# A change to a kernel

A Trainium2 kernel in raw Bass. Each change is traced through the code before it is run; then its result is given, and at the end why.

## The inputs

The reference program's inputs, by name, type and shape:

~~~text
L0_attn_x: float32 [4, 2048, 256]
L0_attn_Wq: float32 [256, 256]
L0_attn_Wk: float32 [256, 256]
L0_attn_Wv: float32 [256, 256]
L0_attn_Wo: float32 [256, 256]
L0_attn_bo: float32 [256]
L0_ffn_w1: float32 [8, 256, 128]
L0_ffn_b1: float32 [8, 128]
L0_ffn_w2: float32 [8, 128, 256]
L0_ffn_b2: float32 [8, 256]
L0_ffn_centroids: float32 [8, 256]
L0_ffn_w_route: float32 [8, 256]
~~~

## The kernel

This version passes the check below. Parts that the changes do not touch are left out, as marked.

~~~python
import math
from collections import namedtuple
from contextlib import ExitStack
import concourse.bass as bass
from concourse import mybir
F32 = mybir.dt.float32
BF16 = mybir.dt.bfloat16
F32R = mybir.dt.float32r
I32 = mybir.dt.int32
ALU = mybir.AluOpType
ACT = mybir.ActivationFunctionType
AX = mybir.AxisListType
P = 128
B, N, D = 4, 2048, 256
H, HD = 16, 16
E, F = 8, 128
CH = 512
NC = N // CH
NCH = B * NC
TT = CH // P
KD = D // P
JH = 4
NG = H // JH
NKB = N // P
R = 3
# ... lines 26 to 28 left out
SIDES = 2
PAIRS = JH // SIDES
ROWS = P // SIDES
# ... lines 32 to 34 left out
AHEAD = 5
GROUPS = B * NG
KEPT = 83968
Engines = namedtuple("Engines", "sync tensor scalar gpsimd vector")
Opening = namedtuple("Opening", "prepare_pe prepare_act prepare_pool prepare_dve route_turned route_read att_highs att_lows x_and_bias "
                                "projected with_input statistics roots norm turned spread routed scores_read scored_back gate scored exped first_product")
def done(n):
    return n + 1 + LEAD
def two_before(n):
    return n - 1 + LEAD
def wait_alone(eng, semaphore, value, passed):
    eng.wait_ge(semaphore, value)
    eng.sem_inc(passed, 1)
def where(eng, flag, value):
    return eng.If(eng.value_load(flag[0:1, 0:1], min_val=0, max_val=1) == value)
def layer_kernel(nc, x, wqkv, wo, bo, w1, b1, w2, b2, lowest, cent, wr, cos, sin, tri, causal, head_mask, ident, out):
    ctx = ExitStack()
    with ctx:
        def sb(name, shape, dt=F32):
            return ctx.enter_context(nc.sbuf_tensor(name, shape, dt))
# ... lines 55 to 61 stand in the diff
        last = nc.sbuf_usable_end // 32 * 32
        sb("kept", [P, (KEPT + 64) // 4])
        kept = Area(nc, first, first + KEPT)
        ident_sb = kept("ident_sb", [P, P])
        load_const(nc, ctx, sb, sem, ident, ident_sb)
        bounded = kept("bounded", [1, 1], I32)
        projection = kept.offset
        weights = ExpertWeights(kept, sem)
        weights.inputs(kept)
        chunks = ChunkInputs(Area(nc, weights.inputs_at, first + KEPT), [sem(f"c_att_loaded{u}") for u in range(2)], x,
                             att_dram)
        attend(nc, ctx, Area(nc, projection, first + KEPT), Area(nc, first + KEPT + 64, last), x, wqkv, cos, sin,
               head_mask, tri, causal, ident_sb, bank, bounded, parts_dram, v_dram, att_dram, chunks,
               Area(nc, chunks.end, first + KEPT), weights, (wo, bo, w1, b1, w2, b2, lowest, cent, wr), out)
class Area:
    def __init__(self, nc, offset, end):
        self.nc, self.offset, self.end = nc, offset, end
    def __call__(self, name, shape, dt=F32):
        t = self.nc.alloc_sbuf_tensor_at(name, shape, dt, offset=self.offset)
        self.offset += (4 * math.prod(shape[1:]) + 31) // 32 * 32
        assert self.offset <= self.end, (name, self.offset, self.end)
        return t
def load_const(nc, ctx, sb, sem, ident, ident_sb):
    loaded = sem("ident_loaded")
    with nc.Block() as block:
        @block.sync
        def _(sp):
            sp.dma_start(ident_sb[:], ident).then_inc(loaded, 16)
            sp.wait_ge(loaded, 16)
class Heads:
# ... lines 92 to 99 stand in the diff
        self.x_sb = [sb(f"c_x_sb{u}", [P, TT, D]) for u in range(2)]
        self.loaded, self.x, self.att_dram, self.end = loaded, x, att_dram, sb.offset
    def load(self, sp, n, u):
        sp.dma_start(self.att_sb[u][:], self.att_dram[bass.ds(n, 1)].rearrange("o (k p) t -> p (o k) t", p=P))\
          .then_inc(self.loaded[u], 16)
        sp.dma_start(self.x_sb[u][:], self.x[bass.ds(n * CH, CH), :].rearrange("(t p) d -> p t d", p=P))\
          .then_inc(self.loaded[u], 16)
LOADS = 2 * SIDES * R + 1
def qk_loads(heads, parts_dram, b, g, t=(slice(0, N), slice(0, N))):
    for to, picked, q in ((heads.q, QPART, 0), (heads.k, KPART, 1)):
        for side in range(SIDES):
            for r, part in enumerate(picked):
                row = side * ROWS + r * HD
                by_head = parts_dram[part, q, bass.ds(b, 1)].rearrange("o (d g j s) t -> s d (o g) j t", g=NG, j=PAIRS, s=SIDES)
                if t[q] is not None:
                    yield (to[row:row + HD, :, t[q]].bitcast(F32),
                           by_head[side, :, bass.ds(g, 1), :, t[q]].rearrange("d o j t -> d (o j) t"))
def load_heads(sp, heads, parts_dram, v_dram, b, g, loaded, queries=slice(0, NC), keys=slice(0, NC)):
    tokens = [None if chunks is None else slice(chunks.start * CH, chunks.stop * CH) for chunks in (queries, keys)]
# ... lines 119 to 127 stand in the diff
        self.bo_sb = sb("c_bo", [P, TT, D])
        self.w1_sb = [sb(f"c_w1{i}", [P, KD, E, F], F32R) for i in range(2)]
        self.b1_sb = sb("c_b1", [P, E])
        self.w2_sb = [sb(f"c_w2{i}", [P, E, D], F32R) for i in range(2)]
        self.b2_in = sb("c_b2_in", [3 * E, D])
        self.lowest_sb = sb("c_lowest", [3 * E, 1])
        self.b2_high = sb("c_b2_high", [3 * E, D], F32R)
        self.b2_sb = sb("c_b2", [3 * E, D], F32R)
        self.cent_sb = sb("c_cent", [E, D])
        self.cent_sq = sb("c_cent_sq", [E, D])
        self.cent_n = sb("c_cent_n", [E, 1])
        self.cent_s = sb("c_cent_s", [E, 1])
        self.cent_half = sb("c_cent_half", [E, 1])
        self.wr_sb = sb("c_wr", [E, D])
        self.loaded = sem("c_weights_loaded")
# ... lines 143 to 153 left out
    def load(self, sp, wo, bo, w1, b1, w2, b2, lowest, cent, wr):
# ... lines 155 to 161 left out
        for to, source in transfers:
            sp.dma_start(to, source).then_inc(self.loaded, 16)
        self.count = len(transfers)
    def highs(self, nc, dve):
# ... lines 166 to 169 left out
        dve.wait_ge(self.loaded, 16 * self.count)
# ... lines 171 to 192 left out
class Part:
    def __init__(self, c, kb, at, off, width):
        self.c, self.kb = c, kb
        self.columns, self.queries = slice(at, at + width), slice(off, off + width)
        self.tokens = slice(c * CH + off, c * CH + off + width)
        self.keys = slice(kb * P, (kb + 1) * P)
class Step:
    def __init__(self, g, *parts):
        self.g, self.parts = g, parts
        self.masked = [p.columns.start // P for p in parts if p.kb >= p.c * TT]
def step_order():
    order = []
    def full(c):
        return [Step(g, Part(c, kb, 0, 0, CH)) for kb in range(c * TT)]
# ... lines 207 to 212 left out
    def alternate(diagonal, blocks):
        for i, block in enumerate(blocks):
# ... lines 215 to 232 left out
UNITS = 8
# ... lines 234 to 238 left out
LATER = NCH - AHEAD
# ... lines 240 to 257 left out
def attend(nc, ctx, kept, area, x, wqkv, cos, sin, head_mask, tri, causal, ident_sb, bank, bounded, parts_dram, v_dram,
# ... lines 259 to 264 left out
    sums = area("b_sums", [P, CH // (2 * HD)])
# ... lines 266 to 277 left out
    f_mv = area("f_mv", [P, TT, 2])
    f_var = area("f_var", [P, TT])
    f_rstd = area("f_rstd", [P, TT])
    minus_half = area("f_minus_half", [P, TT])
    qkv_loaded = [sem(f"b_qkv_loaded{u}") for u in range(2)]
    over_first = Area(nc, area.offset, area.end)
    over_both = Area(nc, area.offset, area.end)
    groups = [Heads(area, qkv_loaded[0], 0)]
    over_first.end = area.offset
    over_probs, over_heads = Area(nc, area.offset, area.end), None
    PB = 8
    probs = [area(f"b_probs{i}", [P, 2, CH]) for i in range(PB)]
    over_probs.end = area.offset
    top = Area(nc, area.end - 4 * (2 * PAIRS * N + NKB * JH * 2 * HD), area.end)
    assert area.offset <= top.offset
# ... lines 293 to 299 stand in the diff
    over_both.end = over_probs.end
    opens, experts_run, experts_out_stored = experts(nc, ctx, chunks, weights, ident_sb, bank, out,
                             {"between": between, "kept": behind_chunks, "first": over_first,
                              "probs": Area(nc, over_probs.offset, over_probs.end),
                              "second": Area(nc, over_heads.offset, over_heads.end)})
    unbounded_run = attend_unbounded(nc, ctx, causal, ident_sb, bank, parts_dram, v_dram, att_dram, groups[1], chunks,
                                     over_both)
    homes = (kept, over_probs)
    x_sb = [homes[u](f"a_x{u}", [P, TT, D]) for u in range(2)]
    xn = [homes[u](f"a_xn{u}", [P, TT, D]) for u in range(2)]
    xnT = [[homes[u](f"a_xnT{u}{i}", [P, KD, CH], F32R) for i in range(2)] for u in range(2)]
    over_w_in = Area(nc, over_probs.offset, over_probs.end)
    w_in = over_probs("a_w_in", [P, KD, 3 * D])
    gram = over_probs("a_gram", [P, NT, KD * P])
    head_sb = over_probs("a_head_mask", [P, D])
    homes = (kept, over_heads)
    cosed = [homes[q](f"a_cosed{q}", [P, KD, CH]) for q in range(2)]
    sined = [homes[q](f"a_sined{q}", [P, KD, CH]) for q in range(2)]
# ... lines 318 to 324 stand in the diff
    gram_step = sem("a_gram_step")
    limits_turned = sem("a_limits_turned")
    weights_loaded = sem("a_weights_loaded")
    angles_loaded = [sem(f"a_angles_loaded{c}") for c in range(NC)]
    x_loaded = [sem(f"a_x_loaded{u}") for u in range(2)]
    consts_set = sem("a_consts_set")
    ln_step = sem("a_ln_step")
    var_ready = sem("a_var_ready")
    std_ready = sem("a_std_ready")
    factors_ready = sem("a_factors_ready")
    shift_ready = sem("a_shift_ready")
    xn_ready = sem("a_xn_ready")
    xnT_summed = sem("a_xnT_summed")
    xnT_high_ready = sem("a_xnT_high_ready")
    xnT_ready = sem("a_xnT_ready")
# ... lines 340 to 350 left out
    v_stored = [sem(f"a_v_stored{u}") for u in range(2)]
# ... lines 352 to 358 left out
    unit_read = sem("f_unit_read")
# ... lines 360 to 378 left out
    for n, step in enumerate(steps):
        for part in step.parts:
            first_of.setdefault((step.g, part.c), n)
            last_of[step.g, part.c] = n
    finished = sorted(last_of, key=last_of.get)
    finished_at = {last_of[chunk]: z for z, chunk in enumerate(finished)}
    group_end = [max(last_of[g, c] for c in range(NC)) for g in range(GROUPS)]
# ... lines 386 to 390 left out
    for n, step in enumerate(steps):
        for part in step.parts:
            chunk = step.g, part.c
# ... lines 394 to 401 left out
        return bank[:, 2 * (r % 3):2 * (r % 3) + 2, :]
    def scores_slot(m):
        return slot(ring_at[True, m])
    def unit_slot(j):
        return slot(ring_at[False, j])
    def batch_and_chunk(n):
        return n // NC, n % NC
    def all_out(sp, at):
        for stored in experts_out_stored:
            sp.wait_ge(stored, 16 * ((at + NCH) // 2 + 1))
    with nc.Block() as block:
        @block.sync
        def _(sp):
            def load_x(n, to, loaded):
# ... lines 416 to 423 stand in the diff
                    sp.dma_start(parts_dram[i, q, b, :, c * CH:(c + 1) * CH].rearrange("(k p) t -> p k t", p=P),
                                 pair[:, i].bitcast(F32)).then_inc(stored, 16)
            def load_angles(c):
                for to, source in ((cos_sb, cos), (sin_sb, sin)):
                    sp.dma_start(to[:, c * CH:(c + 1) * CH], source[:, c * CH:(c + 1) * CH]).then_inc(angles_loaded[c], 16)
            load_x(0, x_sb[0], x_loaded[0])
            sp.dma_start(w_in[:], wqkv.rearrange("(k p) n -> p k n", p=P)).then_inc(weights_loaded, 16)
            load_x(1, x_sb[1], x_loaded[1])
            load_angles(0)
            sp.dma_start(head_sb[:], head_mask).then_inc(head_loaded, 16)
            load_angles(1)
            sp.wait_ge(xn_ready, 1 + LEAD)
            load_x(2, x_sb[0], x_loaded[0])
            load_angles(2)
            load_angles(3)
            sp.dma_start(tri_sb[:], tri).then_inc(tri_loaded, 16)
            def all_stored(n):
                for u in range(2):
                    count = (n - u + 2) // 2
                    sp.wait_ge(parts_stored[u], 16 * STORES * (count + 1))
                    sp.wait_ge(v_stored[u], 16 * (count + 1))
            for n in range(AHEAD):
                u = n % 2
                for later in ((n + 3, n + 4) if n == 0 else (n + 4,)):
                    if later < AHEAD:
                        sp.wait_ge(xn_ready, done(later - 2))
                        load_x(later, x_sb[later % 2], x_loaded[later % 2])
                if n + 3 == AHEAD:
                    sp.wait_ge(xn_ready, done(AHEAD - 1))
                    load_x(AHEAD, x_sb[0], f_x_loaded)
                if n == 4:
                    all_stored(3)
                    load_heads(sp, groups[0], parts_dram, v_dram, 0, 0, groups[0].loaded, slice(3, 4), slice(2, 4))
                sp.wait_ge(v_ready, done(n))
                store_v(n, v_sb[u], v_stored[u])
# ... lines 459 to 461 left out
                if n == 2:
                    all_stored(1)
                    load_heads(sp, groups[0], parts_dram, v_dram, 0, 0, first_loaded, slice(0, 2), slice(0, 2))
                if n == 3:
                    all_stored(2)
                    load_heads(sp, groups[0], parts_dram, v_dram, 0, 0, second_loaded, slice(2, 3), None)
            def load_later(i):
                sp.wait_ge(f_xn_ready, i)
                load_x(AHEAD + i, x_sb[0], f_x_loaded)
            load_later(1)
            all_stored(AHEAD - 1)
            load_heads(sp, groups[1], parts_dram, v_dram, 0, 1, groups[1].loaded)
            def store_chunk(z):
                g, c = finished[z]
                sp.wait_ge(o_ready, z + 1)
                for j in range(JH):
                    row = (g % NG * JH + j) * HD
                    sp.dma_start(att_dram[g // NG * NC + c, row:row + HD, :],
                                 o_norm[z % 2][j * 2 * HD:j * 2 * HD + HD, :]).then_inc(o_stored[z % 2], 16)
            def load_group(g):
                sp.wait_ge(steps_summed, group_end[g - 2] + 1)
                if g % NG == 0:
                    projected = g + NC - AHEAD
# ... lines 485 to 487 left out
                load_heads(sp, groups[g % 2], parts_dram, v_dram, g // NG, g % NG, groups[g % 2].loaded)
            for n in range(len(steps)):
                g, at = place(n)
                if at == 4 and g == GROUPS - 2:
                    sp.wait_ge(weights.low_ready, 1)
                    for k in range(2):
                        sp.wait_ge(o_stored[k], 16 * JH * (NC * NG // 2))
                    for n in range(2):
                        chunks.load(sp, n, n)
                if at == 5 and g >= 1:
                    store_chunk(NC * g - 1)
# ... lines 499 to 505 left out
                if at == 13:
                    store_chunk(NC * g)
                if at == 18 and g < LATER:
                    sp.wait_ge(f_part_low, 2 * g + 1)
                    store_parts(AHEAD + g, 0, parts[0][0], f_parts_stored[0])
                if at == 22:
                    store_chunk(NC * g + 1)
                if at == 28:
                    store_chunk(NC * g + 2)
                if at == 29 and g + 2 < LATER:
                    load_later(g + 2)
                if at == 31 and g < LATER:
                    sp.wait_ge(unit_read, (g + 1) * UNITS)
                    store_v(AHEAD + g, v_sb[0], f_v_stored)
                if at == 33 and g < LATER:
                    sp.wait_ge(f_part_low, 2 * g + 2)
                    store_parts(AHEAD + g, 1, parts[0][1], f_parts_stored[1])
            store_chunk(len(finished) - 1)
            for k in range(2):
                sp.wait_ge(o_stored[k], 16 * JH * len(finished) // 2)
# ... lines 526 to 534 left out
        def _(pe):
# ... lines 536 to 564 left out
            for n in range(AHEAD):
                u = n % 2
                pe.wait_ge(xnT_ready, done(n))
                for t in range(NT):
# ... lines 569 to 575 left out
                    if t == KD - 1 and n + 1 < AHEAD:
# ... lines 577 to 583 left out
            def slot_free(r):
                if r >= 3:
# ... lines 586 to 588 left out
                    else:
                        pe.wait_ge(unit_read, j + 1)
                elif r >= 1:
                    pe.wait_ge((rot_ready[0], k_read)[r - 1], AHEAD + 1)
            def scores(m):
                n, pair = m // 2, m % PAIRS
                g, parts = steps[n].g, steps[n].parts
                c, kb = parts[0].c, parts[0].kb
                if g == 0 and pair == 0:
# ... lines 598 to 601 left out
                    if c == 2 and kb == c * TT:
# ... lines 603 to 606 left out
                for part in parts:
                    for side in range(SIDES):
                        of = slice(side * ROWS, side * ROWS + R * HD)
                        mm = pe.matmul(scores_slot(m)[:, side, part.columns], k_sb[g % 2][of, pair, part.keys],
                                       q_sb[g % 2][of, pair, part.tokens], start=True, stop=True)
                mm.then_inc(scores_summed, 1)
            def outputs(n):
                g, parts = steps[n].g, steps[n].parts
                if steps[n].masked:
                    pe.wait_ge(probs_masked, masks_by[n + 1])
                else:
                    pe.wait_ge(probs_ready, 2 * n + 2)
                for i, part in enumerate(parts):
                    chunk = g, part.c
                    if first_of[chunk] == n:
                        if freed_by[chunk]:
                            pe.wait_ge(o_copied, freed_by[chunk])
                        else:
                            pe.wait_ge(v_ready, done(AHEAD - 1))
                            if half[chunk] == 1:
                                pe.wait_ge(gram_step, 5)
# ... lines 628 to 634 stand in the diff
                if kind == ROUTE:
                    opens.route_turned(pe, to[:, 0, :])
                elif kind in (P0A, P0B):
                    opens.projected(pe, 0, 0, kind - P0A, to[:, 0, :])
                elif kind == T0:
                    opens.turned(pe, 0, 0, to)
                elif kind == ROUTED0:
                    opens.routed(pe, 0, 0, to[:, 0, :])
                elif kind == BACK0:
                    opens.scored_back(pe, 0, to[:, 0, :])
                elif kind in (P1A, P1B):
                    opens.projected(pe, 1, 1, kind - P1A, to[:, 0, :])
                else:
                    opens.turned(pe, 1, 1, to)
            def unit(j):
                i, kind = j // UNITS, j % UNITS
# ... lines 651 to 655 left out
                if kind < Q:
                    pe.wait_ge(f_xn_ready, i + 1)
                    for t in range(TT):
                        mm = pe.transpose(to[:, 0, t * P:(t + 1) * P], xn[0][:, t, kind * P:(kind + 1) * P], ident_sb[:])
                elif kind < V:
                    pe.wait_ge(unit_read, i * UNITS + Q)
                    mm = qk_column(to[:, 0, :], kind - Q, 0)
                else:
                    for t in range(2):
                        mm = v_rows(to[:, 0, t * D:(t + 1) * D], 2 * (kind - V) + t, 0)
# ... lines 666 to 670 left out
            pe.wait_ge(v_ready, done(AHEAD - 1))
# ... lines 672 to 698 left out
        def _(act):
# ... lines 700 to 707 left out
            def normed(n, u):
                act.wait_ge(factors_ready, n + 1)
                act.wait_ge(xn_ready, done(n) - 1)
                for t in range(TT):
                    ins = nc.scalar.activation(shift[:, t], mv[:, t, 0:1], ACT.Copy, scale=rstd[:, 1, t:t + 1])
                ins.then_inc(shift_ready, 1)
                act.wait_ge(shift_ready, n + 1)
                act.wait_ge(xnT_summed, two_before(n))
                for t in range(TT):
                    ins = nc.scalar.activation(xn[u][:, t], x_sb[u][:, t], ACT.Identity, bias=shift[:, t],
                                               scale=rstd[:, 0, t:t + 1])
                ins.then_inc(xn_ready, 1)
            def turned(n, u):
                act.wait_ge(xnT_summed, done(n))
                nc.scalar.copy(xnT[u][0][:], bank[:, 0:KD, :]).then_inc(xnT_high_ready, 1)
            def high(n, u, q):
                act.wait_ge(rot_ready[q], n + 2)
                nc.scalar.copy(parts[u][q][:, 0], rot[u][q][:]).then_inc(part_high, 1)
            def q_high(n, u):
                act.wait_ge(parts_stored[u], 16 * STORES * (n // 2 + 1))
                high(n, u, 0)
            act.wait_ge(consts_set, 4)
            spread(0)
            normed(0, 0)
            spread(1)
            turned(0, 0)
            normed(1, 1)
            spread(2)
            turned(1, 1)
            q_high(0, 0)
            for n in range(AHEAD):
                u = n % 2
                if n + 2 < AHEAD:
                    normed(n + 2, u)
# ... lines 742 to 749 stand in the diff
                    spread(n + 3)
                if n + 2 < AHEAD:
                    turned(n + 2, u)
# ... lines 753 to 758 stand in the diff
                    act.wait_ge(steps_summed, (m - PB) // 2 + 1)
                nc.scalar.activation(probs[m % PB][:], scores_slot(m), ACT.Exp, scale=1.0 / HD).then_inc(probs_ready, 1)
                if m % 2 == 1 and place(m // 2) == (GROUPS - 1, 16):
                    opens.exped(act, 0)
                    opens.prepare_act(act)
            act.wait_ge(steps_summed, len(steps))
            experts_run.scalar(act, 0)
            act.wait_ge(gram_step, 8)
            with where(act, bounded, 0):
                unbounded_run.scalar(act)
                experts_run.scalar(act, NCH)
        @block.gpsimd
        def _(pool):
            nc.gpsimd.memset(eps[:], 1e-5).then_inc(consts_set, 1)
            nc.gpsimd.memset(minus_half[:], -0.5).then_inc(consts_set, 1)
# ... lines 774 to 780 stand in the diff
                pool.wait_ge(part_high, n * 2 + q + 1)
                nc.gpsimd.tensor_tensor(parts[u][q][:, 1], rot[u][q][:], parts[u][q][:, 0].bitcast(F32),
                                        ALU.subtract).then_inc(part_low, 1)
            def k_rotated(n, u):
                pool.wait_ge(k_read, n + 2)
                nc.gpsimd.tensor_tensor(rot[u][1][:, 0], cosed[1][:, 0], sined[1][:, 1], ALU.subtract)
                nc.gpsimd.tensor_tensor(rot[u][1][:, 1], cosed[1][:, 1], sined[1][:, 0], ALU.add).then_inc(rot_ready[1], 1)
            pool.wait_ge(weights_loaded, 16)
            nc.gpsimd.tensor_copy(w[0][:], w_in[:]).then_inc(w_high_ready, 1)
            low(0, 0, 0)
            k_rotated(0, 0)
            for n in range(AHEAD):
                u = n % 2
                low(n, u, 1)
                if n + 1 < AHEAD:
                    low(n + 1, 1 - u, 0)
                    k_rotated(n + 1, 1 - u)
            def root(i):
                pool.wait_ge(f_var_ready, i + 1)
                pool.wait_ge(consts_set, 4)
                nc.gpsimd.tensor_tensor(f_rstd[:], f_var[:], minus_half[:], ALU.pow).then_inc(f_rstd_ready, 1)
            def rotated(i, q):
                pool.wait_ge(unit_read, i * UNITS + (K, V)[q])
                if i + q == 0:
                    pool.wait_ge(part_low, done(AHEAD - 1) * 2)
# ... lines 806 to 810 left out
                if i == 0:
                    pool.wait_ge(parts_stored[0], 16 * STORES * ((AHEAD + 1) // 2 + 1))
# ... lines 813 to 820 left out
            def masks(n):
                for m in (2 * n, 2 * n + 1):
                    pool.wait_ge(probs_ready, m + 1)
                    blocks = probs[m % PB][:].rearrange("p s (b q) -> p s b q", q=P)
                    first, last = steps[n].masked[0], steps[n].masked[-1]
                    of = blocks[:, :, first:last + 1:max(last - first, 1), :]
                    nc.gpsimd.tensor_tensor(of, of, tri_sb[:].unsqueeze(2).to_broadcast([P, 2, len(steps[n].masked), P]),
# ... lines 828 to 862 left out
        def _(dve):
# ... lines 864 to 866 left out
            def statistics(n, u):
                dve.wait_ge(x_loaded[u], 16 * (n // 2 + 1))
                for t in range(TT):
                    ins = nc.vector.bn_stats(stats[:, t], x_sb[u][:, t])
                ins.then_inc(ln_step, 1)
                dve.wait_ge(ln_step, n + 1)
                dve.wait_ge(shift_ready, n)
                for t in range(TT):
                    ins = nc.vector.bn_aggr(mv[:, t], stats[:, t])
                ins.then_inc(var_ready, 1)
# ... lines 877 to 884 left out
            def rotate(n, u, q):
                def table(of_angles):
                    c = n % NC
                    return of_angles[:, c * CH:(c + 1) * CH].unsqueeze(1).to_broadcast([P, KD, CH])
                dve.wait_ge(qk_summed, n * 2 + q + 1)
                if q == 0 and n < NC:
# ... lines 891 to 918 left out
            for n in range(AHEAD):
                u = n % 2
                if n + 2 < AHEAD:
# ... lines 922 to 924 left out
                if n + 1 < AHEAD:
                    lows(n + 1, 1 - u)
                if n + 2 < AHEAD:
# ... lines 928 to 930 left out
            def bound():
# ... lines 932 to 938 left out
                nc.vector.tensor_scalar(largest[:, 0:1], within[:, 0:1], (SCORE_BOUND * HD / D) ** 2, None, ALU.is_le)\
# ... lines 940 to 942 left out
            def later_statistics(i):
                dve.wait_ge(f_x_loaded, 16 * (i + 1))
                for t in range(TT):
                    ins = nc.vector.bn_stats(f_stats[:, t], x_sb[0][:, t])
                ins.then_inc(f_ln_step, 1)
                dve.wait_ge(f_ln_step, 2 * i + 1)
                for t in range(TT):
                    ins = nc.vector.bn_aggr(f_mv[:, t], f_stats[:, t])
                ins.then_inc(f_ln_step, 1)
                dve.wait_ge(f_ln_step, 2 * i + 2)
                nc.vector.tensor_scalar(f_var[:], f_mv[:, :, 1], 1e-5, None, ALU.add).then_inc(f_var_ready, 1)
            def later_normed(i):
                dve.wait_ge(f_rstd_ready, i + 1)
                if i == 0:
                    dve.wait_ge(xnT_summed, done(AHEAD - 1))
                else:
                    dve.wait_ge(unit_summed, (i - 1) * UNITS + Q)
                for t in range(TT):
                    ins = nc.vector.tensor_scalar(xn[0][:, t], x_sb[0][:, t], f_mv[:, t, 0:1], f_rstd[:, t:t + 1],
                                                  ALU.subtract, ALU.mult)
                ins.then_inc(f_xn_ready, 1)
            def opening_unit(kind, of):
                if kind == ROUTE:
                    opens.route_read(dve, of[:, 0, :], unit_read)
                elif kind in (P0A, P0B):
                    opens.with_input(dve, 0, 0, kind - P0A, of[:, 0, :], unit_read)
                elif kind == T0:
                    opens.spread(dve, 0, 0, of, unit_read, LATER * UNITS + T0 + 1)
                elif kind == ROUTED0:
                    opens.scores_read(dve, 0, of[:, 0, :], unit_read)
                elif kind == BACK0:
                    opens.gate(dve, 0, 0, 2, of[:, 0, :])
                    opens.scored(dve, 0, unit_read)
                elif kind in (P1A, P1B):
                    opens.with_input(dve, 1, 1, kind - P1A, of[:, 0, :], unit_read)
                else:
                    opens.spread(dve, 1, 1, of, unit_read, LATER * UNITS + T1 + 1)
            def opening(i, at):
# ... lines 981 to 985 left out
                if first and at == 30:
                    opens.statistics(dve, 0, 0, unit_read, LATER * UNITS + P0B + 1)
# ... lines 988 to 1002 left out
                if second and at == 23:
                    opens.statistics(dve, 1, 1, unit_read, LATER * UNITS + P1B + 1)
# ... lines 1005 to 1008 left out
            def unit(j):
                i, kind = j // UNITS, j % UNITS
                of = unit_slot(j)
                if i >= LATER:
                    opening_unit(j - LATER * UNITS, of)
                    return
                dve.wait_ge(unit_summed, j + 1)
                if kind < Q:
                    nc.vector.tensor_copy(xnT[0][0][:, kind], of[:, 0, :]).then_inc(f_xnT_high, 1)
                    dve.wait_ge(f_xnT_high, i * KD + kind + 1)
                    nc.vector.tensor_tensor(xnT[0][1][:, kind], of[:, 0, :], xnT[0][0][:, kind].bitcast(F32), ALU.subtract)\
                      .then_inc(unit_read, 1)
                elif kind < V:
                    q, t = (kind - Q) // KD, (kind - Q) % KD
                    c = (AHEAD + i) % NC
                    if t == 0:
                        dve.wait_ge(f_rot_ready, 2 * i + q)
                    nc.vector.tensor_tensor(cosed[0][:, t], of[:, 0, :], cos_sb[:, c * CH:(c + 1) * CH], ALU.mult)
                    nc.vector.tensor_tensor(sined[0][:, t], of[:, 0, :], sin_sb[:, c * CH:(c + 1) * CH], ALU.mult)\
                      .then_inc(unit_read, 1)
                else:
                    a = kind - V
                    if kind == V:
                        if i == 0:
# ... lines 1033 to 1040 stand in the diff
                dve.wait_ge(steps_summed, last_of[g, c] + 1)
                nc.vector.transpose(o_sb[k][:], bank[:, 6 + half[g, c], :]).then_inc(o_copied, 1)
                dve.wait_ge(o_copied, z + 1)
                by_token = o_sb[k][:].rearrange("p (b r) -> p b r", r=2 * HD)
                nc.vector.reciprocal(sums[:].unsqueeze(2), by_token[:, :, HD:HD + 1]).then_inc(norm_step, 1)
                dve.wait_ge(norm_step, 2 * z + 1)
                nc.vector.tensor_tensor(by_token[:, :, 0:HD], by_token[:, :, 0:HD],
                                        sums[:].unsqueeze(2).to_broadcast([P, CH // (2 * HD), HD]), ALU.mult)\
                  .then_inc(norm_step, 1)
                dve.wait_ge(norm_step, 2 * z + 2)
                if z >= 2:
                    dve.wait_ge(o_stored[k], 16 * JH * (z // 2))
                nc.vector.transpose(o_norm[k][:], o_sb[k][:]).then_inc(o_ready, 1)
            later_statistics(0)
            later_normed(0)
# ... lines 1056 to 1062 left out
                if at == 16 and i + 1 < LATER:
                    later_statistics(i + 1)
                if at == 27 and i + 1 < LATER:
                    later_normed(i + 1)
                if at == 12 and i == LATER + 1:
                    weights.highs(nc, dve)
                if at == 12 and i == LATER + 2:
                    weights.lows(nc, dve)
                opening(i, at)
            normalise(len(finished) - 1)
            experts_run.vector(dve, 0)
            dve.wait_ge(gram_step, 8)
            with where(dve, bounded, 0):
                unbounded_run.vector(dve)
                experts_run.vector(dve, NCH)
# ... lines 1078 to 1084 stand in the diff
    minus_top = sb("g_minus_top", [P, 1])
    probs = sb("g_probs", [P, N])
    probsT = sb("g_probsT", [P, N])
    o_sb = sb("g_o", [2 * HD, P])
    sums = sb("g_sums", [2 * HD, P])
    o_norm = sb("g_on", [2 * HD, P])
    passed = sem("g_passed")
    causal_loaded = sem("g_causal_loaded")
    qkv_loaded = sem("g_qkv_loaded")
    scores_summed = sem("g_scores_summed")
    scores_masked = sem("g_scores_masked")
    top_found = sem("g_top_found")
    top_negated = sem("g_top_negated")
    probs_ready = sem("g_probs_ready")
    probs_turned = sem("g_probs_turned")
# ... lines 1100 to 1106 left out
    GT = JH * NKB
    def over_tiles(eng, group, tile):
        with eng.Fori(0, B) as b:
            with eng.Fori(0, NG) as g:
                i = b * NG + g
                group(b, g, i)
                for j in range(JH):
                    for c in range(NC):
                        for s in range(TT):
                            tile(b, g, j, c, s, i * GT + j * NKB + c * TT + s)
    def none(b, g, i):
        pass
    def sync(sp):
        sp.dma_start(causal_sb[:], causal).then_inc(causal_loaded, 16)
        sp.sem_inc(o_stored, 16)
        def load(b, g, i):
# ... lines 1123 to 1130 stand in the diff
            sp.dma_start(att_dram[bass.ds(b * NC + c, 1), bass.ds(g * JH * HD + j * HD, HD), s * P:(s + 1) * P]
                         .rearrange("o d t -> (o d) t"), o_norm[0:HD, :]).then_inc(o_stored, 16)
        over_tiles(sp, load, store)
        sp.wait_ge(o_stored, 16 * (B * NG * GT + 1))
        for n in range(2):
            chunks.load(sp, n, n)
    def tensor(pe):
        def loaded(b, g, i):
            wait_alone(pe, qkv_loaded, 16 * LOADS * (i + 1), passed)
        def tile(b, g, j, c, s, n):
            of = slice(j % SIDES * ROWS, j % SIDES * ROWS + R * HD)
            for k in range(NC):
                mm = pe.matmul(bank[:, k, :], q_sb[of, j // SIDES, c * CH + s * P:c * CH + (s + 1) * P],
                               k_sb[of, j // SIDES, k * CH:(k + 1) * CH], start=True, stop=True)
            mm.then_inc(scores_summed, 1)
            pe.wait_ge(probs_ready, n + 1)
            for k in range(NKB):
                mm = pe.transpose(bank[:, k // TT, k % TT * P:(k % TT + 1) * P], probs[:, k * P:(k + 1) * P],
                                  ident_sb[:])
# ... lines 1150 to 1156 stand in the diff
    def scalar(act):
        def tile(b, g, j, c, s, n):
            act.wait_ge(top_negated, n + 1)
            nc.scalar.activation(probs[:], scores[:], ACT.Exp, bias=minus_top[:, 0:1]).then_inc(probs_ready, 1)
            act.wait_ge(probs_turned, n + 1)
            nc.scalar.copy(probsT[:].rearrange("p (k t) -> p k t", k=NC), bank[:, 0:NC, :])\
              .then_inc(probsT_ready, 1)
        over_tiles(act, none, tile)
    def vector(dve):
        dve.wait_ge(causal_loaded, 16)
        def tile(b, g, j, c, s, n):
            wait_alone(dve, scores_summed, n + 1, passed)
            nc.vector.scalar_tensor_tensor(
                out=scores[:].rearrange("p (k t) -> p k t", k=NC), in0=bank[:, 0:NC, :], scalar=1.0 / HD,
                in1=causal_sb[:, N - P - s * P - c * CH:2 * N - P - s * P - c * CH].rearrange("p (k t) -> p k t", k=NC),
# ... lines 1172 to 1177 left out
            nc.vector.tensor_copy(o_sb[:], bank[0:2 * HD, 4, 0:P]).then_inc(o_copied, 1)
            wait_alone(dve, o_copied, n + 1, passed)
            nc.vector.stream_shuffle(sums[:], o_sb[:], [HD + r % HD for r in range(2 * HD)])\
# ... lines 1181 to 1188 left out
def experts(nc, ctx, chunks, weights, ident_sb, bank, out, areas):
# ... lines 1190 to 1195 left out
    sb = areas["between"]
# ... lines 1197 to 1211 left out
    kept = sb("c_kept", [P, TT, E])
# ... lines 1213 to 1216 left out
    homes = (areas["kept"], areas["first"])
    att = [[homes[u](f"c_att{u}{i}", [P, KD, CH], F32R) for i in range(2)] for u in range(2)]
    x2 = [homes[u](f"c_x2{u}", [P, TT, D]) for u in range(2)]
    xn = [homes[u](f"c_xn{u}", [P, TT, D]) for u in range(2)]
    sb = areas["first"]
    xnT32 = [sb(f"c_xnT32{u}", [P, KD, CH]) for u in range(2)]
    xnT = [[sb(f"c_xnT{u}{i}", [P, KD, CH], F32R) for i in range(2)] for u in range(2)]
    sb = areas["probs"]
# ... lines 1225 to 1231 left out
    att_loaded = chunks.loaded
    out_stored = [sem(f"c_out_stored{u}") for u in range(2)]
    consts_set = sem("c_consts_set")
# ... lines 1235 to 1280 left out
    def prepare_pool(pool):
        nc.gpsimd.memset(minus_half[:], -0.5).then_inc(consts_set, 1)
        nc.gpsimd.memset(half[:], 0.5).then_inc(consts_set, 1)
# ... lines 1284 to 1298 left out
    def route_read(dve, of, read):
        dve.wait_ge(routeT_summed, 1)
        dve.wait_ge(route_ready, 1)
        nc.vector.tensor_copy(route[:, :, 0:2 * E], of[:, 0:KD * 2 * E].rearrange("p (k e) -> p k e", k=KD))\
# ... lines 1303 to 1322 left out
    def with_input(dve, n, u, half_of, of, read):
# ... lines 1324 to 1326 left out
        nc.vector.tensor_tensor(tiles, of.rearrange("p (b d) -> p b d", b=2), tiles, ALU.add).then_inc(read, 1)
    def statistics(dve, n, u, read, count):
        dve.wait_ge(read, count)
        for t in range(TT):
            ins = nc.vector.bn_stats(stats[:, t], x2[u][:, t])
        ins.then_inc(ln_step, 1)
    def roots(pool, n):
        pool.wait_ge(consts_set, 2)
# ... lines 1335 to 1337 left out
    def norm(dve, n, u, stage):
# ... lines 1339 to 1343 left out
        if stage in (1, 2):
            dve.wait_ge(x2_ready, n + 1)
            for t in HALVES[stage - 1]:
                ins = nc.vector.bn_stats(stats[:, t], x2[u][:, t])
            if stage == 2:
                ins.then_inc(ln_step, 1)
        if stage == 3:
            wait_alone(dve, ln_step, n * LN_STEPS + 1, passed)
            for t in range(TT):
                ins = nc.vector.bn_aggr(mv[:, t], stats[:, t])
            ins.then_inc(ln_step, 1)
# ... lines 1355 to 1360 left out
        if stage in (4, 5):
            for t in HALVES[stage - 4]:
                ins = nc.vector.tensor_scalar(xn[u][:, t], x2[u][:, t], mv[:, t, 0:1], rstd[:, t:t + 1],
                                              ALU.subtract, ALU.mult)
        if stage == 5:
            ins.then_inc(xn_ready, 1)
# ... lines 1367 to 1375 left out
    def spread(dve, n, u, of, read, count):
        dve.wait_ge(xnT_summed, done(n))
        nc.vector.tensor_copy(xnT32[u][:], of).then_inc(read, 1)
# ... lines 1379 to 1389 left out
    def scores_read(dve, n, of, read):
        dve.wait_ge(scoresT_summed, n + 1)
        nc.vector.tensor_copy(scoresT[:], of[:, 0:P]).then_inc(scoresT_ready, 1)
# ... lines 1393 to 1397 left out
    def gate(dve, n, u, stage, of=None):
        def link(ins):
            ins.then_inc(gate_step, 1)
# ... lines 1401 to 1411 left out
        if stage == 2:
            dve.wait_ge(scores_summed, n + 1)
            link(nc.vector.tensor_copy(scored[:], of[:, P:2 * P].rearrange("p (t e) -> p t e", t=TT)[:, :, 0:2 * E]))
        if stage == 3:
            for t in range(TT):
                ins = nc.vector.scalar_tensor_tensor(out=logits[:, t], in0=scored[:, t, 0:E],
                                                     scalar=length[u][:, t:t + 1],
                                                     in1=scored[:, t, E:2 * E], op0=ALU.mult, op1=ALU.add)
            link(ins)
        if stage == 4:
            for t in range(TT):
                ins = nc.vector.max(top[:, t], logits[:, t])
            link(ins)
        if stage == 5:
            link(nc.vector.tensor_tensor(shifted[:], logits[:], top[:, :, 0:1].to_broadcast([P, TT, E]), ALU.subtract))
        if stage == 6:
            link(nc.vector.tensor_tensor(kept[:], logits[:], top[:, :, 1:2].to_broadcast([P, TT, E]), ALU.is_ge))
        if stage == 7:
            dve.wait_ge(exps_ready, n + 1)
            link(nc.vector.tensor_tensor(kept[:], kept[:], exps[:], ALU.mult))
        if stage == 8:
            link(nc.vector.tensor_reduce(total[:], kept[:], AX.X, ALU.add))
        if stage == 9:
            link(nc.vector.reciprocal(total[:], total[:]))
        if stage == 10:
            nc.vector.tensor_tensor(gates[u][:], kept[:], total[:].unsqueeze(2).to_broadcast([P, TT, E]),
# ... lines 1438 to 1462 left out
    def sync(sp, at):
# ... lines 1464 to 1471 left out
        def body(i, u, chunk, n, ahead):
# ... lines 1473 to 1477 left out
            sp.dma_start(out[bass.ds(chunk * CH, CH), :].rearrange("(t p) d -> p t d", p=P), y[u][:])\
              .then_inc(out_stored[u], 16)
        over_chunks(sp, at, body, apart=2)
# ... lines 1481 to 1542 left out
    def scalar(act, at):
        def att_highs(n, i, u):
            act.wait_ge(att_loaded[u], 32 * (i + 1))
            act.wait_ge(o_summed, 2 * (n - 1))
            nc.scalar.copy(att[u][0][:], att_sb[u][:]).then_inc(att_high, 1)
        def spread_out(n, u):
            act.wait_ge(xnT_summed, done(n))
            nc.scalar.copy(xnT[u][0][:], bank[:, 4:4 + KD, :]).then_inc(xnT_high_ready, 1)
            nc.scalar.copy(xnT32[u][:], bank[:, 4:4 + KD, :]).then_inc(xnT_high_ready, 1)
        def scores_out(n):
            act.wait_ge(scoresT_summed, n + 1)
            nc.scalar.copy(scoresT[:], bank[:, 2, 0:P]).then_inc(scoresT_ready, 1)
        def hidden(n, e):
# ... lines 1556 to 1561 left out
            nc.scalar.copy(hid[0][:, e, :], hid32[e % HB][:]).then_inc(hid_high, 1)
# ... lines 1563 to 1574 left out
        def body(i, u, chunk, n, ahead):
            for e in range(E):
# ... lines 1577 to 1580 left out
                if e == 0:
                    act.wait_ge(gatesT_summed, n + 1)
                    nc.scalar.copy(gatesT[:], bank[0:3 * E, 2, :]).then_inc(gatesT_ready, 1)
# ... lines 1584 to 1616 left out
    def vector(dve, at):
# ... lines 1618 to 1621 left out
        def add(n, i, u, m):
# ... lines 1623 to 1626 left out
            if e < E:
                for t in (2 * a, 2 * a + 1):
                    ins = nc.vector.scalar_tensor_tensor(
# ... lines 1630 to 1632 left out
            else:
                if a == 0:
                    dve.wait_ge(out_stored[u], 16 * (i + 1))
                ins = nc.vector.tensor_tensor(y[u][:, 2 * a:2 * a + 2],
                                              bank[:, Y_BANKS[m % 3], :].rearrange("p (b d) -> p b d", b=2),
                                              acc[u][:, 2 * a:2 * a + 2], ALU.add)
            ins.then_inc(y_added, 1)
# ... lines 1640 to 1663 left out
def kernel(**inputs):
# ... lines 1665 to 1669 left out
    inv_freq = (np.float32(1.0) / np.power(np.float32(10000.0), np.arange(0, HD, 2, dtype=np.float32) / np.float32(HD)))
# ... lines 1671 to 1674 left out
    halves = np.arange(D).reshape(H, HD // 2, 2).transpose(2, 1, 0).ravel()
    tri = (np.arange(P)[None, :] >= np.arange(P)[:, None]).astype(np.float32)
    causal = np.where(np.arange(2 * N - P)[None, :] - (N - P) <= np.arange(P)[:, None], 0.0, -10000.0).astype(np.float32)
    arrays = {
        "x": f("L0_attn_x").reshape(B * N, D),
# ... lines 1680 to 1689 left out
    aps = {k: nc.dram_tensor(k, a.shape, mybir.dt.from_np(a.dtype), kind="ExternalInput").ap() for k, a in arrays.items()}
    out = nc.dram_tensor("out", (B * N, D), F32, kind="ExternalOutput").ap()
    layer_kernel(nc, **aps, out=out)
    r = run_bass_kernel_spmd(nc, [arrays], core_ids=[0])
    return r.results[0]["out"].reshape(B, N, D)
~~~

## The check

Each version is built for the chip and then run in the instruction-level simulator with its race detector on. The run must end, and the outputs must be finite and agree with the reference within bounds. A version can fail by a data race, a semaphore race, a deadlock, NaN or inf, wrong values, a read of memory that it has not written, or a refusal by the build. The simulator fills memory that was never written with NaN and refuses most reads of bytes that still belong to an earlier tile.

## Change 1, to the kernel above

~~~diff
--- before.py
+++ after.py
@@ -55,7 +55,7 @@
         def sem(name):
             return ctx.enter_context(nc.semaphore(name))
         parts_dram = nc.dram_tensor("parts_dram", (2, 2, B, D, N), F32, kind="Internal").ap()
-        v_dram = nc.dram_tensor("v_dram", (B, P, NG, NKB, JH * 2 * HD), F32, kind="Internal").ap()
+        v_dram = nc.dram_tensor("v_dram", (B, P, NG, NC, HD * TT * JH), F32, kind="Internal").ap()
         att_dram = nc.dram_tensor("att_dram", (NCH, D, CH), F32, kind="Internal").ap()
         bank = ctx.enter_context(nc.psum_tensor("bank", [P, 8, CH], F32))
         first = (nc.sbuf_base + 31) // 32 * 32
@@ -92,8 +92,10 @@
     def __init__(self, sb, loaded, u):
         self.q = sb(f"b_q{u}", [P, PAIRS, N], F32R)
         self.k = sb(f"b_k{u}", [P, PAIRS, N], F32R)
-        self.v = sb(f"b_v{u}", [P, NKB, JH, 2 * HD])
+        self.v = sb(f"b_v{u}", [P, NC, 2 * HD, TT * JH])
         self.loaded = loaded
+    def values(self, kb, j):
+        return self.v[:, kb // TT, :, kb % TT * JH + j]
 class ChunkInputs:
     def __init__(self, sb, loaded, x, att_dram):
         self.att_sb = [sb(f"c_att_sb{u}", [P, KD, CH]) for u in range(2)]
@@ -119,9 +121,7 @@
     for to, source in qk_loads(heads, parts_dram, b, g, tokens):
         sp.dma_start(to, source).then_inc(loaded, 16)
     if keys is not None:
-        blocks = slice(keys.start * TT, keys.stop * TT)
-        sp.dma_start(heads.v[:, blocks].rearrange("p k j r -> p (k j r)"),
-                     v_dram[b, :, g, blocks].rearrange("p k r -> p (k r)")).then_inc(loaded, 16)
+        sp.dma_start(heads.v[:, keys, 0:HD].rearrange("p c d r -> p c (d r)"), v_dram[b, :, g, keys]).then_inc(loaded, 16)
 class ExpertWeights:
     def __init__(self, sb, sem):
         self.wo_sb = [sb(f"c_wo{i}", [P, KD, D], F32R) for i in range(2)]
@@ -293,7 +293,7 @@
     between = Area(nc, area.offset, top.offset)
     over_heads = Area(nc, top.offset, top.end)
     groups.append(Heads(top, qkv_loaded[1], 1))
-    q_sb, k_sb, v_heads = [h.q for h in groups], [h.k for h in groups], [h.v for h in groups]
+    q_sb, k_sb, v_heads = [h.q for h in groups], [h.k for h in groups], [h.values for h in groups]
     w = [kept(f"a_w{i}", [P, KD, 3 * D], F32R) for i in range(2)]
     cos_sb = kept("cos_sb", [P, N])
     sin_sb = kept("sin_sb", [P, N])
@@ -318,7 +318,8 @@
     rot = [[kept("a_rot00", [P, KD, CH]), over_heads("a_rot01", [P, KD, CH])],
            [over_w_in("a_rot10", [P, KD, CH]), over_heads("a_rot11", [P, KD, CH])]]
     parts = [[homes[u](f"a_parts{u}{q}", [P, 2, KD, CH], F32R) for q in range(2)] for u in range(2)]
-    v_sb = [homes[u](f"a_v{u}", [P, NG, TT, JH, 2 * HD]) for u in range(2)]
+    homes = (kept, over_probs)
+    v_sb = [homes[u](f"a_v{u}", [P, NG, HD, TT * JH]) for u in range(2)]
     passed = sem("a_passed")
     head_loaded = sem("a_head_loaded")
     gram_summed = sem("a_gram_summed")
@@ -416,8 +417,7 @@
                 sp.dma_start(to[:], x[n * CH:(n + 1) * CH, :].rearrange("(t p) d -> p t d", p=P)).then_inc(loaded, 16)
             def store_v(n, v, stored):
                 b, c = batch_and_chunk(n)
-                sp.dma_start(v_dram[b, :, :, c * TT:(c + 1) * TT, :].rearrange("p g t r -> p g (t r)"),
-                             v[:].rearrange("p g t j r -> p g (t j r)")).then_inc(stored, 16)
+                sp.dma_start(v_dram[b, :, :, c], v[:].rearrange("p g d r -> p g (d r)")).then_inc(stored, 16)
             def store_parts(n, q, pair, stored):
                 b, c = batch_and_chunk(n)
                 for i in range(2):
@@ -628,7 +628,7 @@
                     more = any(later.c == part.c for later in parts[i + 1:])
                     for j in range(JH):
                         mm = pe.matmul(bank[2 * HD * j:2 * HD * (j + 1), 6 + half[chunk], part.queries],
-                                       v_heads[g % 2][:, part.kb, j, :], probs[(2 * n + j // 2) % PB][:, j % 2, part.columns],
+                                       v_heads[g % 2](part.kb, j), probs[(2 * n + j // 2) % PB][:, j % 2, part.columns],
                                        start=(first_of[chunk] == n), stop=(last_of[chunk] == n and not more))
                 mm.then_inc(steps_summed, 1)
             def opening_unit(kind, to):
@@ -742,8 +742,8 @@
                 act.wait_ge(v_summed, n + 1)
                 act.wait_ge(v_stored[u], 16 * (n // 2 + 1))
                 for a in range(2):
-                    ins = nc.scalar.copy(v_sb[u][:, :, 2 * a:2 * a + 2, :, 0:HD],
-                                         bank[:, 6 + a, :].rearrange("p (t g j d) -> p g t j d", t=2, g=NG, j=JH))
+                    ins = nc.scalar.copy(v_sb[u][:, :, :, 2 * a * JH:2 * (a + 1) * JH].rearrange("p g d (t j) -> p g d t j", j=JH),
+                                         bank[:, 6 + a, :].rearrange("p (t g j d) -> p g d t j", t=2, g=NG, j=JH))
                 ins.then_inc(v_ready, 1)
                 high(n, u, 1)
                 if n + 3 < AHEAD:
@@ -753,6 +753,7 @@
                 if n + 1 < AHEAD:
                     q_high(n + 1, 1 - u)
             act.wait_ge(part_low, done(AHEAD - 2) * 2)
+            act.wait_ge(v_stored[1], 16 * (AHEAD // 2 + 1))
             for m in range(2 * len(steps)):
                 act.wait_ge(scores_summed, m + 1)
                 if m >= PB:
@@ -774,7 +775,7 @@
             pool.sem_inc(part_low, LEAD * 2)
             pool.sem_inc(rot_ready[1], 1)
             for u in range(2):
-                nc.gpsimd.memset(v_sb[u][:, :, :, :, HD:2 * HD], 1.0).then_inc(consts_set, 1)
+                nc.gpsimd.memset(groups[u].v[:, :, HD:2 * HD], 1.0).then_inc(consts_set, 1)
                 pool.sem_inc(parts_stored[u], 16 * STORES)
                 pool.sem_inc(v_stored[u], 16)
             def low(n, u, q):
@@ -1033,8 +1034,9 @@
                             dve.wait_ge(v_stored[0], 16 * ((AHEAD + 1) // 2 + 1))
                         else:
                             dve.wait_ge(f_v_stored, 16 * i)
-                    nc.vector.tensor_copy(v_sb[0][:, :, 2 * a:2 * a + 2, :, 0:HD],
-                                          of[:, 0, :].rearrange("p (t g j d) -> p g t j d", t=2, g=NG, j=JH)).then_inc(unit_read, 1)
+                    nc.vector.tensor_copy(
+                        v_sb[0][:, :, :, 2 * a * JH:2 * (a + 1) * JH].rearrange("p g d (t j) -> p g d t j", j=JH),
+                        of[:, 0, :].rearrange("p (t g j d) -> p g d t j", t=2, g=NG, j=JH)).then_inc(unit_read, 1)
             def normalise(z):
                 g, c = finished[z]
                 k = z % 2
@@ -1078,7 +1080,7 @@
 def attend_unbounded(nc, ctx, causal, ident_sb, bank, parts_dram, v_dram, att_dram, heads, chunks, sb):
     def sem(name):
         return ctx.enter_context(nc.semaphore(name))
-    q_sb, k_sb, v_sb = heads.q, heads.k, heads.v
+    q_sb, k_sb = heads.q, heads.k
     causal_sb = sb("g_causal", [P, 2 * N - P])
     scores = sb("g_scores", [P, N])
     top = sb("g_top", [P, 1])
@@ -1123,8 +1125,8 @@
             wait_alone(sp, o_stored, 16 * (i * GT + 1), passed)
             for to, source in qk_loads(heads, parts_dram, b, g):
                 sp.dma_start(to, source).then_inc(qkv_loaded, 16)
-            sp.dma_start(v_sb[:].rearrange("p k j r -> p (k j r)"),
-                         v_dram[bass.ds(b, 1), :, bass.ds(g, 1)].rearrange("o p e k r -> (o p e) (k r)"))\
+            sp.dma_start(heads.v[:, :, 0:HD].rearrange("p c d r -> p c (d r)"),
+                         v_dram[bass.ds(b, 1), :, bass.ds(g, 1)].rearrange("o p e c r -> (o p e) c r"))\
               .then_inc(qkv_loaded, 16)
         def store(b, g, j, c, s, n):
             wait_alone(sp, o_ready, n + 1, passed)
@@ -1150,7 +1152,7 @@
             mm.then_inc(probs_turned, 1)
             pe.wait_ge(probsT_ready, n + 1)
             for k in range(NKB):
-                mm = pe.matmul(bank[0:2 * HD, 4, 0:P], v_sb[:, k, j, :], probsT[:, k * P:(k + 1) * P],
+                mm = pe.matmul(bank[0:2 * HD, 4, 0:P], heads.values(k, j), probsT[:, k * P:(k + 1) * P],
                                start=(k == 0), stop=(k == NKB - 1))
             mm.then_inc(o_summed, 1)
         over_tiles(pe, loaded, tile)
~~~

### Trace

1. Inventory, in diff order.
- `v_dram`: last dims become `NC, HD*TT*JH` = 4, 256.
- `Heads.v`: becomes `[P, NC, 2*HD, TT*JH]`, with a new method `values`.
- `load_heads`: one DMA, rows `0:HD` only.
- `v_heads`: becomes a list of methods.
- `v_sb[u]`: becomes `[P, NG, HD, TT*JH]`; slot 1 moves from `over_heads` to `over_probs`.
- `store_v`: new shapes.
- `outputs`: stationary operand through `values`.
- ACT v copy: permuted patterns.
- ACT: one added wait on `v_stored[1]`.
- Pool: memset of ones now goes to `groups[u].v[:, :, HD:2*HD]`.
- DVE v unit: permuted patterns.
- `attend_unbounded`: drops its `v_sb`, loads rows `0:HD`, uses `heads.values`.

2. Sizes of the heads. `Heads.v` was 16*4*32*4 = 8192 bytes and is now 4*32*16*4 = 8192. `top` reserves 4*(2*2*2048 + 16*4*32) = 40960 bytes. q takes 0..16384, k 16384..32768, v 32768..40960. That still fits exactly.

3. Do the ones in `groups[1].v` survive the projection phase, given that `over_heads` overlays `top`? Contents of `over_heads`: `a_cosed1` 4096, `a_sined1` 4096, `a_rot01` 4096, `a_rot11` 4096, and two `a_parts1q` of 2*2*512*4 = 8192 each. The sum is 32768. The old `a_v1` occupied 32768..40960, precisely the new home of the ones. The added `homes = (kept, over_probs)` removes that tenant, so nothing printed in this phase touches 32768..40960. `groups[0].v` comes from `area` directly; only `first` and `over_both` overlay it, and those serve the experts and the unbounded path.

4. Does `a_v1` fit in `over_probs`? The limit is 8 probs tiles of 4096 = 32768. Used: `a_x1` 4096, `a_xn1` 4096, two `a_xnT1i` 8192, giving 16384. `w_in` is 2*768*4 = 6144, giving 22528. `gram` is `NT`*256*4. `NT` is on a left-out line; the unit kinds have four q/k columns (8 units less 2 transposes and 2 v), which suggests 4, so 4096 and 26624. `head_sb` 1024 gives 27648. `a_v1` is 4*16*16*4 = 4096, giving 31744. There are 1024 bytes spare. `a_rot10` lies in `over_w_in` at 16384..20480, away from it.

5. `a_v1` at 27648..31744 now overlays `probs[6]` (24576..28672) and `probs[7]`. The reader is the SP DMA of `store_v` for n = 1 and 3. The exps at m = 6 and 7 overwrite it. Is that ordered? The new line is `act.wait_ge(v_stored[1], 16 * (AHEAD // 2 + 1))` = 48. Increments: `pool.sem_inc(v_stored[u], 16)` 16, n=1 gives 32, n=3 gives 48. All are needed and all arrive, so neither a hang nor an early pass. ACT wrote `a_v1` itself, and the store follows `v_ready`. The store for n=3 is issued before ACT's wait can block it: at n=3 SP waits before it only for `v_ready` of 3, which ACT already gave, and its earlier waits need nothing that ACT does after this line. Closed.

6. First write of `a_v1` at n=1: ACT waits `v_stored[1] >= 16`, the initial increment. At n=3 it waits 32, after the n=1 store. No other buffer shares these bytes in that phase, since `gram` and `head_sb` end at 27648.

7. Are the ones ordered before PE reads them? Pool increments `consts_set` after each memset: eps, minus_half, then two, for 4. ACT does `act.wait_ge(consts_set, 4)` before any work, and later increments `probs_ready`. PE waits on `probs_ready` or on `probs_masked`, which Pool gives after `probs_ready`. The chain holds for both groups. The loads write rows `0:HD`, and the ones are rows `HD:2*HD`, so the DMA and memset bytes are disjoint and no new order is needed between them.

8. Index map. The ACT copy for a=0 writes columns 0:8, viewed as t=2, j=4, from bank columns `(t g j d)`. For a=1 it writes 8:16. So column = t*JH + j with t in 0..3. `values(kb, j)` reads `kb // TT`, column `kb % TT * JH + j`. For kb=0, j=0: chunk 0, column 0. For kb=6, j=3: chunk 1, column 11. For kb=15, j=3: chunk 3, column 15. Result shape is [128, 32], step 16 elements: 16 values then 16 ones, as `o_sb` and the `HD:HD + 1` divisor expect.

9. DMA shapes. Store: `v_dram[b, :, :, c]` is [128, 4, 256] and the source is [128, 4, 256]. Load with `slice(0, 2)`: destination [128, 2, 256] with row step 512, source [128, 2, 256]. `slice(2, 4)` covers the rest. The full load is [128, 4, 256]. Partitions stay in dim 0. One DMA as before, so `LOADS` = 13 still counts right. `store_v` still gives 16.

10. Are the permuted copies legal? The output steps are g 256, d 16, t 4, j 1, with t and j mergeable. The PSUM input has g 64, d 1, t 256, j 16, which is four free dims that do not merge. The Trainium skill's SBUF page takes partitions from dim 0 with a separate channel count and describes a 4-D tensor layout, so four free steps fit. The old code also handed five-dim patterns, though mergeable ones. All are fp32, and PSUM is only read. Non-contiguous PSUM reads cost time only. The stationary step of 16 fp32 elements stays inside its row.

11. DVE's later units write `v_sb[0]` only, behind `v_stored[0]` 16*4 = 64 (initial, n=0, 2, 4) and then `f_v_stored`. Unchanged. `a_v0` shrinks by 4096 in `kept`, with no later `kept` allocation shown.

12. Do the ones persist? For the bounded path, groups 2 to 15 reload only rows `0:HD`. The experts' `first` area is wanted after group 14 and `second` after group 15; their allocations and waits are largely left out, but those bytes were `Heads.v` before as well. The unbounded branch is different: it runs after `experts_run`, reads `groups[1].values`, and no longer reloads the ones. If the left-out `second` allocations pass 32768 bytes, its divisors would be wrong. The allocations are not printed, and the branch runs only under `where(..., bounded, 0)`. The printed lines prove neither condition.

13. Weighing. The riskiest new access is `a_v1` beneath `probs[6]` and `probs[7]`, closed by the added `v_stored[1]` wait. The ones in `groups[1].v` are closed by the 32768-byte sum of `over_heads`. What remains is the four-free-dim copy in the build and the ones on the unbounded branch. Neither is established as a fault, so the forecast is a pass, with wrong values from that branch as the leading alternative.

Verdict before the run: it passes the check (chance of passing: 80 in 100).

### Result

The version passed the check. It also gave the right result on a Trainium2 chip.

## Why change 1 passed

A near version read memory that it had not written, or went out of bounds:

~~~text
RuntimeError: Attempt to read data for sbuf tensor b_v1_127 (id: 68) accessed memory that's potentially conflicting with
  - a_v1_212 (line 80, 
~~~

From that version to this one:

~~~diff
--- before.py
+++ after.py
@@ -319,4 +319,5 @@
            [over_w_in("a_rot10", [P, KD, CH]), over_heads("a_rot11", [P, KD, CH])]]
     parts = [[homes[u](f"a_parts{u}{q}", [P, 2, KD, CH], F32R) for q in range(2)] for u in range(2)]
+    homes = (kept, over_probs)
     v_sb = [homes[u](f"a_v{u}", [P, NG, HD, TT * JH]) for u in range(2)]
     passed = sem("a_passed")
@@ -753,4 +754,5 @@
                     q_high(n + 1, 1 - u)
             act.wait_ge(part_low, done(AHEAD - 2) * 2)
+            act.wait_ge(v_stored[1], 16 * (AHEAD // 2 + 1))
             for m in range(2 * len(steps)):
                 act.wait_ge(scores_summed, m + 1)
~~~

The change writes the ones once, with `nc.gpsimd.memset(groups[u].v[:, :, HD:2 * HD], 1.0)`, and every load fills only `heads.v[:, keys, 0:HD]`. The ones in `groups[1].v` must therefore outlive the projection phase, although `top` is shared with `over_heads`. There cosed, sined, two rot tiles and two parts tiles end at byte 32768, where `b_v1` begins. With the old `homes = (kept, over_heads)`, `a_v1` would take 4096 bytes from 32768, inside `b_v1`. The line `homes = (kept, over_probs)` before `v_sb` prevents that.

The near version lacks that line. Its message names a read of `b_v1` conflicting with `a_v1`: the tile's bytes had been taken by the other tensor. The message shown does not name the reading instruction; a matmul through `values` is likely, since the loads do not restore the ones.

The move puts `a_v1` under the last probs tiles, while the SP store may still read it. `act.wait_ge(v_stored[1], 16 * (AHEAD // 2 + 1))` waits for 48: 16 from Pool and 16 from each store of chunks 1 and 3. The skill's DMA page makes the full completion count the proof that a DMA has finished. No run shown removes this wait alone.

The trace in hindsight. Step 3 decided it, by the 32768-byte sum and the moved `a_v1`; step 5 closed the cost of the move. In step 10 the steps g 64, d 1, t 256, j 16 follow from `(t g j d)` with two t, four g, four j and sixteen d, and no two neighbours merge, so the count of four free dims stands. The partition dim is counted apart from them, and "so four free steps fit" is borne out by the build. Step 4 guessed `NT` as 4 from a left-out line, and steps 11 and 12 rested on left-out allocations. The pass settles the build doubt on the permuted copies. The ones on the unbounded branch remain open, as no run shown is known to take it.

To carry over. When constants once reloaded with each tile are instead written once into its home, add up in bytes every tensor overlaid on that home. For any tensor moved away, check that the new tenant waits for its last DMA read.
